# Reordering of the first feed-forward block's hidden products around the last attention steps, with separate release of the two halves' PSUM banks

A Trainium2 kernel in raw Bass, reviewed for correctness before it was run.

## The reference

~~~python
import numpy as np
import jax
import jax.numpy as jnp
def _softmax(x, axis=-1):
    return jax.nn.softmax(x, axis=axis)
def _gelu(x):
    return jax.nn.gelu(x, approximate=True)
def _silu(x):
    return jax.nn.silu(x)
def _sigmoid(x):
    return jax.nn.sigmoid(x)
def _layernorm(x, axis=-1, eps=1e-05):
    m = jnp.mean(x, axis=axis, keepdims=True)
    v = jnp.var(x, axis=axis, keepdims=True)
    return (x - m) / jnp.sqrt(v + eps)
def _scatter_add(tgt, idx, src, axis=0):
    return tgt.at[idx].add(src)
def _segment_sum(src, seg, n):
    return jax.ops.segment_sum(src, seg, n)
kernel_name = 'mk_xattn_ffn_d1_seqx_r4_818720'
def setup_inputs(seed: int=0):
    np.random.seed(seed)
    _w = jnp.asarray
    def _rec_inputs():
        import jax
        import jax.numpy as jnp
        _rk = jax.random.key(seed)
        x = -0.0003929 + 0.9999 * jax.random.normal(jax.random.fold_in(_rk, 1), (16, 128, 1024), jnp.float32)
        _lenS = 128 - jax.random.randint(jax.random.fold_in(_rk, 7), (16,), 0, max(1, 128 // 4) + 1, jnp.int32)
        _lenS2 = 128 - jax.random.randint(jax.random.fold_in(_rk, 8), (16,), 0, max(1, 128 // 4) + 1, jnp.int32)
        _ctx_4096P = jax.random.normal(jax.random.fold_in(_rk, 11), (16, 16, 1024), jnp.float32)
        _ctx_4096c = jax.random.dirichlet(jax.random.fold_in(_rk, 511), 0.3 * jnp.ones((16,), jnp.float32), (16, 128))
        _ctx_4096t = jnp.einsum('bsk,bkd->bsd', _ctx_4096c, _ctx_4096P)
        _ctx_4096t = _ctx_4096t * jax.lax.rsqrt(jnp.mean(jnp.square(_ctx_4096t)) + 1e-12) * 0.953939
        ctx_4096 = 2.81802e-05 + 1.00001 * (_ctx_4096t + 0.3 * jax.random.normal(jax.random.fold_in(_rk, 611), (16, 128, 1024), jnp.float32))
        _validS = jnp.arange(128)[None, :] < _lenS[:, None]
        _validS2 = jnp.arange(128)[None, :] < _lenS2[:, None]
        _causal = jnp.tril(jnp.ones((128, 128), dtype=bool))
        mask_SxS2_bk0 = jnp.logical_not(jnp.broadcast_to(_validS2[0:1, :], (128, 128)))
        return (x, ctx_4096, mask_SxS2_bk0)
    x, ctx_4096, mask_SxS2_bk0 = _rec_inputs()
    def _L0_xattn_setup():
        import jax, jax.numpy as jnp
        import numpy as np
        N_HEAD = 32
        D_MODEL = 1024
        N_KV_GROUPS = 8
        D_HEAD = D_MODEL // N_HEAD
        H_PER_G = N_HEAD // N_KV_GROUPS
        KV_DIM = N_KV_GROUPS * D_HEAD
        B, S = (2, 512)
        key = jax.random.key(seed)
        ks = jax.random.split(key, 8)
        q = jax.random.normal(ks[0], (B, S, D_MODEL), dtype=jnp.float32)
        k = jax.random.normal(ks[1], (B, S, D_MODEL), dtype=jnp.float32)
        v = jax.random.normal(ks[2], (B, S, D_MODEL), dtype=jnp.float32)
        mask = jnp.tril(jnp.ones((S, S), dtype=bool))
        w_q = jax.random.uniform(ks[3], (D_MODEL, D_MODEL), dtype=jnp.float32) * 0.02
        w_k = jax.random.uniform(ks[4], (KV_DIM, D_MODEL), dtype=jnp.float32) * 0.02
        w_v = jax.random.uniform(ks[5], (KV_DIM, D_MODEL), dtype=jnp.float32) * 0.02
        w_out = jax.random.uniform(ks[6], (D_MODEL, D_MODEL), dtype=jnp.float32) * 0.02
        return {'q': q, 'k': k, 'v': v, 'w_q': w_q, 'w_k': w_k, 'w_v': w_v, 'w_out': w_out, 'mask': mask}
    _L0_xattn_all = _L0_xattn_setup()
    _L0_xattn_in = {k: v for k, v in _L0_xattn_all.items() if k in ('w_q', 'w_k', 'w_v', 'w_out')}
    del _L0_xattn_all
    def _L0_ffn_setup():
        import jax, jax.numpy as jnp
        import numpy as np
        M = 1024
        K = 1024
        def _make_2to4_mask(key, shape):
            scores = jax.random.normal(key, shape)
            g = scores.reshape(shape[0], shape[1] // 4, 4)
            rank = jnp.argsort(jnp.argsort(-jnp.abs(g), axis=-1), axis=-1)
            return (rank < 2).reshape(shape).astype(jnp.float32)
        key = jax.random.key(seed)
        k_x, k_w12, k_b12, k_w3, k_b3, k_m = jax.random.split(key, 6)
        x = jax.random.normal(k_x, (4, 512, K), dtype=jnp.float32)
        w12_dense = jax.random.normal(k_w12, (2 * M, K), dtype=jnp.float32) * (1.0 / np.sqrt(K))
        mask12 = _make_2to4_mask(k_m, (2 * M, K))
        w12 = w12_dense * mask12
        b12 = jax.random.normal(k_b12, (2 * M,), dtype=jnp.float32) * 0.01
        w3 = jax.random.normal(k_w3, (M, M), dtype=jnp.float32) * (1.0 / np.sqrt(M))
        b3 = jax.random.normal(k_b3, (M,), dtype=jnp.float32) * 0.01
        return {'x': x, 'w12': w12, 'b12': b12, 'w3': w3, 'b3': b3}
    _L0_ffn_all = _L0_ffn_setup()
    _L0_ffn_in = {k: v for k, v in _L0_ffn_all.items() if k in ('w12', 'b12', 'w3', 'b3')}
    del _L0_ffn_all
    return {'x': x, 'ctx_4096': ctx_4096, 'mask_SxS2_bk0': mask_SxS2_bk0, 'L0_xattn_w_q': _L0_xattn_in['w_q'], 'L0_xattn_w_k': _L0_xattn_in['w_k'], 'L0_xattn_w_v': _L0_xattn_in['w_v'], 'L0_xattn_w_out': _L0_xattn_in['w_out'], 'L0_ffn_w12': _L0_ffn_in['w12'], 'L0_ffn_b12': _L0_ffn_in['b12'], 'L0_ffn_w3': _L0_ffn_in['w3'], 'L0_ffn_b3': _L0_ffn_in['b3']}
def reference(x, ctx_4096, mask_SxS2_bk0, L0_xattn_w_q, L0_xattn_w_k, L0_xattn_w_v, L0_xattn_w_out, L0_ffn_w12, L0_ffn_b12, L0_ffn_w3, L0_ffn_b3):
    import jax
    import jax.numpy as jnp
    def _L0_xattn_ref(q, k, v, w_q, w_k, w_v, w_out, mask):
        import jax, jax.numpy as jnp
        import numpy as np
        N_HEAD = 32
        D_MODEL = 1024
        N_KV_GROUPS = 8
        D_HEAD = D_MODEL // N_HEAD
        H_PER_G = N_HEAD // N_KV_GROUPS
        KV_DIM = N_KV_GROUPS * D_HEAD
        B, S = (2, 512)
        b, n, _ = q.shape
        s = k.shape[1]
        query = q @ w_q.T
        key = k @ w_k.T
        value = v @ w_v.T
        query = query.reshape(b, n, N_HEAD, D_HEAD).transpose(0, 2, 1, 3)
        query = query.reshape(b, N_KV_GROUPS, H_PER_G, n, D_HEAD)
        key = key.reshape(b, s, N_KV_GROUPS, D_HEAD).transpose(0, 2, 1, 3)
        value = value.reshape(b, s, N_KV_GROUPS, D_HEAD).transpose(0, 2, 1, 3)
        scores = jnp.einsum('bghnd,bgsd->bghns', query, key) / D_HEAD ** 0.5
        scores = jnp.where(mask, scores, jnp.finfo(scores.dtype).min)
        attention = jax.nn.softmax(scores, axis=-1)
        out = jnp.einsum('bghns,bgsd->bghnd', attention, value)
        out = out.transpose(0, 3, 1, 2, 4).reshape(b, n, D_MODEL)
        return out @ w_out.T
    def _L0_ffn_ref(x, w12, b12, w3, b3):
        import jax, jax.numpy as jnp
        import numpy as np
        M = 1024
        K = 1024
        def _make_2to4_mask(key, shape):
            scores = jax.random.normal(key, shape)
            g = scores.reshape(shape[0], shape[1] // 4, 4)
            rank = jnp.argsort(jnp.argsort(-jnp.abs(g), axis=-1), axis=-1)
            return (rank < 2).reshape(shape).astype(jnp.float32)
        x12 = jnp.einsum('bsk,mk->bsm', x, w12) + b12
        x1, x2 = jnp.split(x12, 2, axis=-1)
        x4 = jax.nn.silu(x1) * x2
        return jnp.einsum('bsm,nm->bsn', x4, w3) + b3
    x = x + _L0_xattn_ref(_layernorm(x, axis=-1), ctx_4096, ctx_4096, L0_xattn_w_q, L0_xattn_w_k, L0_xattn_w_v, L0_xattn_w_out, mask_SxS2_bk0)
    x = x + _L0_ffn_ref(_layernorm(x, axis=-1), L0_ffn_w12, L0_ffn_b12, L0_ffn_w3, L0_ffn_b3)
    return x
_drawn_inputs = setup_inputs
def setup_inputs(seed=0):
    import zlib
    import numpy as np
    out = dict(_drawn_inputs(seed))
    spreads = {}
    factors = {'L0_xattn_w_out': 2.855, 'L0_ffn_b12': 30.053, 'L0_ffn_b3': 21.992}
    for name, (base, spread) in spreads.items():
        noise = np.random.default_rng([zlib.crc32(name.encode()), seed]).standard_normal(out[name].shape)
        drawn = base * np.exp(spread * noise) if base else spread * noise
        out[name] = jnp.asarray(drawn.astype(out[name].dtype))
    for name, factor in factors.items():
        out[name] = (out[name] * factor).astype(out[name].dtype)
    return out
~~~

## The kernel before

This version passed the check below.

Parts that the change does not touch are left out, as marked.

~~~python
from contextlib import ExitStack
from itertools import accumulate
import concourse.bass as bass
from concourse import mybir
F32 = mybir.dt.float32
F16 = mybir.dt.float16
BF16 = mybir.dt.bfloat16
U32 = mybir.dt.uint32
U8 = mybir.dt.uint8
ALU = mybir.AluOpType
ACT = mybir.ActivationFunctionType
AX_X = mybir.AxisListType.X
P = 128
D = 1024
KC = D // P
SEQ = 128
HEADS, GROUPS, DH = 32, 8, 32
HPG = HEADS // GROUPS
KV = GROUPS * DH
TOK = 16 * SEQ
U = 2
AB = U * SEQ
NB = TOK // AB
FB = 512
NF = TOK // FB
FT = FB // P
M = D
MC = M // P
HALF = 512
EPS = 1e-5
VW = DH + 1
EXPONENT = 0x7F800000
MASKED = -(2.0 ** 100)
XN_SCALE = 2.0 ** 8
W_SCALE = 2.0 ** 13
Q_FACTOR = 2.0 ** -13 * DH ** -0.5
KV_FACTOR = 2.0 ** -20
C_SCORE = 2.0 ** -14
C_OUT = 2.0 ** -19
C_HID = 2.0 ** -21
C_FFN = 2.0 ** -26
STACKED = 16 * 3
NG = GROUPS * NB
RING = 11
STEPS = GROUPS
FIRST_Q = {0: 0, 1: 2, 2: 4}
FIRST_O = {3: 0, 4: 1, 5: 2, 6: 3}
SECOND_Q = {0: 1, 1: 3, 2: 5, 5: 6, 6: 7}
SECOND_K = {3: 0, 4: 1}
LAST = 7
H_AT = {0: 0, 1: 1, 2: 2, 7: 3, 8: 4, 9: 5, 10: 6}
H_LAST = (7,)
W12_ORDER = (0, 1, 2, 5, 3, 4, 6)
WO_ORDER = (3, 0, 1)
COL = {"q01": (0, 2), "q23": (2, 2), "q45": (4, 2), "q67": (6, 2), "kv": (8, 2), "o": (10, 4)}
COL.update({f"w{m}": (14 + m, 1) for m in range(MC)})
COL.update({f"w3{k}": (22 + k, 1) for k in range(4)})
COL.update({f"ctx{t}": (26 + t, 1) for t in range(NB)})
COL["b12"] = (26 + NB, 1)
COL["w_in"], COL["w_out"] = (14, 8), (22, 4)
NCOL = 27 + NB
W12_COL, W3_COL, CTX_COL = 14, 22, 26
SPREAD_EARLY = (1, 7)
# ... lines 64 to 81 left out
def dense_order():
    n = [("x", r, h) for r in range(2) for h in range(2)]
    n += [("turn", "q01"), ("spread", "q01"), ("turn", "q23"), ("q", 0, 0), ("spread", "q23"), ("q", 0, 1),
          ("turn", "ctx0"), ("spread", "ctx0"), ("turn", "q45"), ("q", 0, 2), ("spread", "q45"), ("q", 0, 3),
          ("turn", "q67"), ("q", 0, 4), ("spread", "q67"), ("q", 0, 5), ("turn", "kv"), ("q", 0, 6), ("spread", "kv"),
          ("q", 0, 7), ("turn", "ctx1"), ("k", 0, 0), ("spread", "ctx1"), ("k", 0, 1)]
    n += [("x", r, h) for r in range(2, 4) for h in range(2)] + [("v", 0, 0), ("v", 0, 1)]
    for t in range(1, NB + 1):
        for s in range(STEPS):
            g, name, (tile, tile2) = GROUPS * (t - 1) + s, top_at(t, s), x_tiles(t, s)
            if name:
                n.append(("turn", name))
            if t < NB and s in FIRST_Q:
                n.append(("q", t, FIRST_Q[s]))
            elif t >= 2 and s in FIRST_O:
                n.append(("o", t - 2, FIRST_O[s]))
            elif t < NB and s == LAST:
                n.append(("v", t, 0))
            if tile is not None:
                n += [("x", tile, 0), ("x", tile, 1)]
            if name and s in SPREAD_EARLY:
                n.append(("spread", name))
            if g >= 3:
                n.append(("a", g - 3))
            if t < NB and s in SECOND_Q:
                n.append(("q", t, SECOND_Q[s]))
            elif t < NB and s in SECOND_K:
                n.append(("k", t, SECOND_K[s]))
            elif t < NB and s == LAST:
                n.append(("v", t, 1))
            if tile2 is not None:
                n += [("x", tile2, 0), ("x", tile2, 1)]
            if t == NB and s in H_AT:
                n += [("h", 0, H_AT[s], k) for k in range(2)]
            if name and s not in SPREAD_EARLY:
                n.append(("spread", name))
    for s in (8, 9, 10):
        n += [("a", NG - 11 + s)] + [("h", 0, H_AT[s], k) for k in range(2)]
    n += [("o", NB - 1, q) for q in range(4)]
    n += [("h", 0, m, k) for m in H_LAST for k in range(2)]
    for f in range(NF):
        if f:
            n += [("h", f, m, k) for m in range(MC) for k in range(2)]
        n += [("y", f, q) for q in range(8)]
    return n
DENSE = {key: i for i, key in enumerate(dense_order())}
def done(*key):
    return DENSE[key] + 1
LOOK_AT = {2: "w{0}", 4: "w3{2}", 6: "w{1}"}
def look_at(t, s):
    return LOOK_AT[s].format(2 * (t - 2), 2 * (t - 2) + 1, t - 2) if 2 <= t < 6 and s in LOOK_AT else None
def max_order():
    n = ["ctx0", "ctx1"]
    for t in range(1, NB):
        for s in range(STEPS):
            if s == 5 and t < NB - 1:
                n.append(f"ctx{t + 1}")
            if look_at(t, s):
                n.append(look_at(t, s))
            if t == NB - 1 and s == 3:
                n.append("b12")
    return n
MAXIMA = max_order()
SPREADS = [key[1] for key in dense_order() if key[0] == "turn"]
HIGHS = [key for key in dense_order() if key[0] in ("x", "a", "q", "k", "v")]
# ... lines 147 to 155 left out
def xattn_ffn(nc, x, ctx_t, mask, wq_t, wk_t, wv_t, wo_t, w12_t, b12_t, w3_t, b3_row, out):
    x_rows = x.rearrange("(r p) d -> r p d", p=P)
    out_rows = out.rearrange("(r p) d -> r p d", p=P)
    x1_dram = nc.dram_tensor("x1_scratch", (TOK, D), F32, kind="Internal").ap()
    x1_rows = x1_dram.rearrange("(r p) d -> r p d", p=P)
    q_dram = nc.dram_tensor("q_scratch", (2, 2, 2, P, 4 * AB), F16, kind="Internal").ap()
    k_dram = nc.dram_tensor("k_scratch", (2, 2, 2, P, AB), F16, kind="Internal").ap()
    with ExitStack() as stack:
        def sb(name, shape, dt):
            return stack.enter_context(nc.sbuf_tensor(name, shape, dt))
        def sem(name):
            return stack.enter_context(nc.semaphore(name))
        KB = 512
# ... lines 169 to 190 left out
        temp = part(arena_in, 62, 2, F32)
        w12_in = [part(arena_in, 8 * m, 8, F32) for m in range(MC)]
        w12 = part(arena_in, 0, 64).rearrange("p (m i s c o) -> p m i s c o", m=MC, i=4, s=2, c=2)
        wo_in = [part(arena_out, 8 * k, 8, F32) for k in range(4)]
        wo = part(arena_out, 0, 32).rearrange("p (k i s c o) -> p k i s c o", k=4, i=4, s=2, c=2)
# ... lines 196 to 201 left out
        yn = [v.rearrange("p (s c n) -> p s c n", s=2, c=KC)
              for v in (part(arena_rows, 0, 16), part(arena_out, 16, 16))]
        hid = part(arena_rows, 16, 16).rearrange("p (s c n) -> p s c n", s=2, c=MC)
        b3_all = part(arena_rows, 32, 4, F32)
        q_part = part(arena_attn, 0, 8).rearrange("p (r s g n) -> p r s g n", r=2, s=2, g=4)
# ... lines 207 to 226 left out
        small = sb("small", [P, 192], F32)
        sizes = (("minus_half", 1), ("b12", 2 * MC), ("b2_scaled", MC), ("c_hid", MC), ("hid_scale", MC), ("c_ffn", 4),
                 ("bound", 8), ("w_es", 2 * NCOL), ("top", 2), ("pair", 2), ("diag", 16), ("ident2", 16),
                 ("out_base", 4), ("c_out", 4), ("stats", 12), ("moments", 4), ("var_scaled", 2), ("rstd", 2))
# ... lines 231 to 241 left out
        B_SCORE = [stack.enter_context(nc.psum_tensor(f"bank_score{r}", [P, U * HALF], F32)) for r in range(2)]
        B_AV = stack.enter_context(nc.psum_tensor("bank_av", [P, HALF], F32))
        B_DENSE = [stack.enter_context(nc.psum_tensor(f"bank_dense{r}", [P, HALF], F32)) for r in range(3)]
# ... lines 245 to 274 left out
        s_ctxload, s_ctx = sem("ctx_loaded"), sem("ctx_ready")
        s_dense, s_dhi, s_dread = sem("dense_done"), sem("dense_hi_done"), sem("dense_read")
        s_qw = [sem("q_spilled_0"), sem("q_spilled_1")]
        s_kw = [sem("k_spilled_0"), sem("k_spilled_1")]
# ... lines 279 to 290 left out
        s_yres, s_yresb = sem("y_res_loaded"), sem("y_res_with_b3")
        s_silu, s_gated, s_hhi, s_hid = sem("silu_done"), sem("gated_done"), sem("hid_hi_done"), sem("hid_ready")
        s_out = [sem(f"out_stored_{u}") for u in range(FT)]
        block = stack.enter_context(nc.Block())
        @block.sync
        def _(sp):
# ... lines 297 to 307 left out
            def turn_tile(r):
                n = r - 2 * NB - FT
                sp.wait_ge(s_rsplit, n + 1)
                if n >= FT:
                    sp.wait_ge(s_dense, done("h", n // FT - 1, MC - 1, 1))
                else:
                    sp.wait_ge(s_dense, done("o", NB - 1, 3))
# ... lines 315 to 320 left out
            def spill_q(t, half):
                if t >= 2:
                    sp.wait_ge(s_qst[half], STACKED * (t - 1))
                sp.wait_ge(s_dread, done("q", t, 4 * half + 3))
                sp.dma_start(q_dram[t % 2, half].rearrange("s p n -> p s n"),
                             q_part[:, half].rearrange("p s g n -> p s (g n)")).then_inc(s_qw[half], 16)
# ... lines 327 to 334 left out
            def spill_k(t, b):
                if t >= 2:
                    sp.wait_ge(s_kst[b], STACKED * (t - 1))
                sp.wait_ge(s_dread, done("k", t, b))
                sp.dma_start(k_dram[t % 2, b].rearrange("s p n -> p s n"), k_part[:, :, b]).then_inc(s_kw[b], 16)
            def stack_k(t, b):
# ... lines 341 to 359 left out
            def store_x1(b, u):
                sp.wait_ge(s_dread, done("o", b, 2 * u + 1))
                sp.dma_start(x1_rows[2 * b + u], x_res[:, u]).then_inc(s_x1[u], 16)
            def load_w12(m, *key):
# ... lines 364 to 395 left out
            for t in range(1, NB + 1):
                a = t - 1
                for s in range(STEPS):
# ... lines 399 to 441 left out
                    if t == NB and s == 0:
                        load_w12(4, "v", NB - 1, 1)
                        load_w12(6, "v", NB - 1, 1)
            turn_prob(NG - 1)
            load_x_res(NB - 1, 1)
            for k in range(2):
                sp.wait_ge(s_score, NG)
                sp.dma_start(w3_in[k], w3_t[k]).then_inc(s_w3load[k], 16)
            sp.wait_ge(s_plo, NG)
            sp.dma_start(late, w12_t[7]).then_inc(s_late, 16)
            for k in range(2, 4):
                sp.wait_ge(s_av, NG)
                sp.dma_start(w3_in[k], w3_t[k]).then_inc(s_w3load[k], 16)
            store_x1(NB - 1, 0)
# ... lines 456 to 461 left out
            for f in range(NF):
# ... lines 463 to 472 left out
                for u in range(FT):
                    sp.wait_ge(s_dread, done("y", f, FT + u))
                    sp.dma_start(out_rows[FT * f + u], y_res[:, u]).then_inc(s_out[u], 16)
                for u in range(FT):
# ... lines 477 to 480 left out
        def _(pool):
# ... lines 482 to 502 left out
            def split_ctx(t):
                pool.wait_ge(s_dread, done("spread", f"ctx{t}"))
                if t:
                    pool.wait_ge(s_dense, done("v", t - 1, 1))
                split_in_place(ctx_next, ctx, scale(f"ctx{t}"), "temp", s_ctx, 4 * t)
            def split_wo(n, k, pieces=range(4)):
                pool.wait_ge(s_dread, done("spread", "o"))
                split_in_place(wo_in[k] if k < 2 else wo_late[k - 2], wo[:, k], scale("o", k), "temp", s_wo, 4 * n, pieces)
            def split_w12(n, m, pieces=range(4)):
                pool.wait_ge(s_dread, done("spread", "w_in"))
                pool.wait_ge(s_w12load[m], 16)
                split_in_place(w12_in[m], w12[:, m], scale("w_in", m), "temp", s_w12, 4 * n, pieces)
            def split_w3(k):
                pool.wait_ge(s_dread, done("spread", "w_out"))
                pool.wait_ge(s_w3load[k], 16)
                split_in_place(w3_in[k], w3[:, k], scale("w_out", k), "late", s_w3, 4 * k)
# ... lines 519 to 563 left out
        def _(act):
# ... lines 565 to 571 left out
            def q_high(m):
                name = f"q{m // 2 * 2}{m // 2 * 2 + 1}"
                if m % 2 == 0:
                    act.wait_ge(s_dread, done("spread", name))
                act.activation(wq[:, m, 0].rearrange("p c o -> p (c o)"), q_in[m // 2][:, D * (m % 2):D * (m % 2) + D],
                               ACT.Copy, scale=scale(name, m % 2)).then_inc(s_whi, 1)
# ... lines 578 to 582 left out
            def o_high():
                act.wait_ge(s_dread, done("spread", "o"))
                act.activation(wo[:, 2, :, 0].rearrange("p i c o -> p i (c o)"),
                               wo_late[0].rearrange("p (i n) -> p i n", i=4), ACT.Copy, scale=scale("o", 2))\
# ... lines 587 to 595 left out
            def x_hi(r, h):
                act.wait_ge(s_dense, done("x", r, h))
                act.activation(turned_tile(r)[:, 0, 4 * h:4 * h + 4],
                               bank("x", r, h)[:, :].rearrange("p (c n) -> p c n", c=4), ACT.Copy).then_inc(s_dhi, 1)
            def attn_hi(g):
                act.wait_ge(s_dense, done("a", g))
                if g >= RING:
# ... lines 603 to 615 left out
            def v_hi(t, u):
# ... lines 617 to 619 left out
                act.activation(v_high[:, t % 2, u, :, 0:DH],
                               bank("v", t, u)[:, 0:KV].rearrange("p (g w) -> p g w", g=GROUPS), ACT.Copy,
                               scale=KV_FACTOR).then_inc(s_dhi, 1)
            def exps(g, u):
                if u == 0:
                    act.wait_ge(s_neg, g + 1)
# ... lines 626 to 632 left out
                ins.then_inc(s_exp, 1)
            def prob_hi(g):
                act.wait_ge(s_exp, 2 * g + 2)
                if g >= 2:
                    act.wait_ge(s_pturn[g % 2], 16 * (g // 2))
                act.activation(p_split[:, g % 2, :, 0], e[:, g % 2], ACT.Copy).then_inc(s_phi, 1)
            def silus(f, m):
                n = MC * f + m
                act.wait_ge(s_dense, done("h", f, m, 0))
                if n == 0:
# ... lines 643 to 647 left out
                act.activation(silu[:, m % 2], bank("h", f, m, 0)[:, :], ACT.Silu, bias=b12[:, m:m + 1],
                               scale=c_hid[:, m:m + 1]).then_inc(s_silu, 1)
            def hid_hi(f, m):
                act.wait_ge(s_gated, MC * f + m + 1)
                if f and m == 0:
                    act.wait_ge(s_dense, done("y", f - 1, 7))
                act.activation(hid[:, 0, m], gated[:, m % 2], ACT.Copy, scale=hid_scale[:, m:m + 1]).then_inc(s_hhi, 1)
            def late_hi():
                act.wait_ge(s_late, 16)
                act.wait_ge(s_w12, 28)
                act.wait_ge(s_dense, done("a", NG - 1))
                act.activation(w12[:, 7, :, 0].rearrange("p i c o -> p i (c o)"),
                               late.rearrange("p (i n) -> p i n", i=4), ACT.Copy, scale=scale("w_in", 7))\
# ... lines 661 to 688 left out
            q_hi(0, 6)
            act.wait_ge(s_dread, done("spread", "kv"))
            act.activation(wk[:, 0].rearrange("p c o -> p (c o)"), k_in, ACT.Copy, scale=scale("kv", 0)).then_inc(s_whi, 1)
            q_hi(0, 7)
            act.activation(wv[:, 0].rearrange("p c o -> p (c o)"), v_in, ACT.Copy, scale=scale("kv", 1)).then_inc(s_whi, 1)
            for k in range(2):
                o_sum(k)
            k_hi(0, 0)
            k_hi(0, 1)
            for r in range(2, 4):
                for h in range(2):
                    x_hi(r, h)
            for k in range(2, 4):
                o_sum(k)
            act.wait_ge(s_vinit, 1)
            v_hi(0, 0)
            v_hi(0, 1)
            for t in range(1, NB + 1):
                for s in range(STEPS):
                    g, (tile, tile2) = GROUPS * (t - 1) + s, x_tiles(t, s)
                    exps(g, 0)
                    if t < NB and s in FIRST_Q:
                        q_hi(t, FIRST_Q[s])
                    elif t < NB and s == LAST:
                        v_hi(t, 0)
                    if tile is not None:
                        x_hi(tile, 0)
                        x_hi(tile, 1)
                    if g >= 3:
                        attn_hi(g - 3)
                    exps(g, 1)
                    if t < NB and s in SECOND_Q:
                        q_hi(t, SECOND_Q[s])
                    elif t < NB and s in SECOND_K:
                        k_hi(t, SECOND_K[s])
                    elif t < NB and s == LAST:
                        v_hi(t, 1)
                    if tile2 is not None:
                        x_hi(tile2, 0)
                        x_hi(tile2, 1)
                    if t == NB and s in H_AT:
                        silus(0, H_AT[s])
                        hid_hi(0, H_AT[s])
                    prob_hi(g)
                    if t == 1 and s == 3:
                        o_high()
            attn_hi(NG - 3)
            silus(0, 4)
            attn_hi(NG - 2)
            hid_hi(0, 4)
            silus(0, 5)
            attn_hi(NG - 1)
            hid_hi(0, 5)
            silus(0, 6)
            hid_hi(0, 6)
            late_hi()
            for m in H_LAST:
                silus(0, m)
                hid_hi(0, m)
            for f in range(NF):
                if f:
                    for m in range(MC):
                        silus(f, m)
                        hid_hi(f, m)
                if f + 1 < NF:
                    for u in range(FT):
                        rows_hi(2 * NB + FT * (f + 1) + u)
        @block.tensor
        def _(pe):
            order = [0]
            def begin(*key):
                n = DENSE[key]
                assert n == order[0], (key, n, order[0])
                order[0] += 1
                if n >= 3:
                    pe.wait_ge(s_dread, n - 2)
                return bank(*key)
            def turn_top(name, count, signal):
# ... lines 767 to 797 left out
            def q_proj(t, m):
                if t == 0:
                    pe.wait_ge(s_wlo, m + 1)
                if m == 0:
                    pe.wait_ge(s_dread, done("x", 2 * t + 1, 1))
                dst = begin("q", t, m)
                product(dst[:, 0:AB], lambda s, c: wq[:, m, s, c], lambda s, c: xn[:, s, c])
# ... lines 805 to 835 left out
            def weigh(g):
                a, m = g // GROUPS, g % GROUPS
                pe.wait_ge(s_pturn[g % 2], 16 * (g // 2 + 1))
                if m == 0:
                    pe.wait_ge(s_dread, done("v", a, 1))
                if g:
                    pe.wait_ge(s_avread, g)
# ... lines 843 to 852 left out
            def out_proj(b, q):
                u, h = q // 2, q % 2
                if q == 0:
                    pe.wait_ge(s_dread, done("a", GROUPS * b + 7))
                if b == 0 and q == 0:
                    pe.wait_ge(s_wo, 12)
# ... lines 859 to 861 left out
                product(dst[:, :].rearrange("p (k o) -> p k o", k=2),
                        lambda s, c: attn_t[:, (GROUPS * b + c) % RING, s, P * u:P * u + P],
                        lambda s, c: wo[:, 2 * h:2 * h + 2, c // 2, s, c % 2])
            def hidden(f, m, k):
                if k == 0 and f == 0 and m < 7:
                    pe.wait_ge(s_w12, 4 * W12_ORDER.index(m) + 4)
                elif k == 0 and f == 0:
                    pe.wait_ge(s_wlo, 12)
                if m == 0 and k == 0 and f == 0:
                    pe.wait_ge(s_dread, done("x", 2 * NB + FT - 1, 1))
                elif m == 0 and k == 0:
                    for r in range(2):
# ... lines 874 to 877 left out
            def ffn_out(f, q):
# ... lines 879 to 881 left out
                if q == 0:
                    pe.wait_ge(s_hid, MC * f + MC - 1)
                def last_hidden(c):
                    if q == 0 and c == KC - 1:
                        pe.wait_ge(s_hid, MC * f + MC)
                dst = begin("y", f, q)
                product(dst[:, :].rearrange("p (k o) -> p k o", k=2), lambda s, c: hid[:, s, c, P * u:P * u + P],
# ... lines 889 to 922 left out
                v_proj(0, u)
            for t in range(1, NB + 1):
                for s in range(STEPS):
                    g, name, (tile, tile2) = GROUPS * (t - 1) + s, top_at(t, s), x_tiles(t, s)
                    scores(g)
                    if name == "o":
                        turn_top(name, 14, s_sum)
                    elif name:
                        turn_top(name, max_count(name), s_max)
                    if t < NB and s in FIRST_Q:
                        q_proj(t, FIRST_Q[s])
                    elif t >= 2 and s in FIRST_O:
                        out_proj(t - 2, FIRST_O[s])
                    elif t < NB and s == LAST:
                        v_proj(t, 0)
                    if tile is not None:
                        turn_x(tile, 0)
                        turn_x(tile, 1)
                    if name and s in SPREAD_EARLY:
                        spread_top(name)
                    if g >= 3:
                        turn_attn(g - 3)
                    if t < NB and s in SECOND_Q:
                        q_proj(t, SECOND_Q[s])
                    elif t < NB and s in SECOND_K:
                        k_proj(t, SECOND_K[s])
                    elif t < NB and s == LAST:
                        v_proj(t, 1)
                    if tile2 is not None:
                        turn_x(tile2, 0)
                        turn_x(tile2, 1)
                    if t == NB and s in H_AT:
                        hidden(0, H_AT[s], 0)
                        hidden(0, H_AT[s], 1)
                    if name and s not in SPREAD_EARLY:
                        spread_top(name)
                    if g >= 2:
                        weigh(g - 2)
            for s in (8, 9, 10):
                turn_attn(NG - 11 + s)
                hidden(0, H_AT[s], 0)
                if s < 10:
                    weigh(NG + s - 10)
                hidden(0, H_AT[s], 1)
            out_proj(NB - 1, 0)
            out_proj(NB - 1, 1)
            out_proj(NB - 1, 2)
            out_proj(NB - 1, 3)
            for m in H_LAST:
                for k in range(2):
                    hidden(0, m, k)
            for f in range(NF):
                if f:
                    for m in range(MC):
                        for k in range(2):
                            hidden(f, m, k)
                for q in range(8):
                    ffn_out(f, q)
        @block.vector
        def _(dve):
            links = [0]
# ... lines 984 to 987 left out
            def gather_top(name):
                k = COL[name][1]
                dve.wait_ge(s_dense, done("turn", name))
                ins = dve.tensor_reduce(top[0:k, 0:1], bank("turn", name)[0:k, 0:P], AX_X, ALU.max)
                ins.then_inc(s_dread, 1)
                dve.wait_ge(s_dread, done("turn", name))
                if name == "b12":
                    dve.tensor_copy(diag[0:1, 0:2, 0:1], top[0:1, 0:1].rearrange("p (a b) -> p a b", a=1)
# ... lines 996 to 1004 left out
            def take_top(name):
                k = COL[name][1]
                dve.wait_ge(s_dense, done("spread", name))
                dve.tensor_copy(w_es[:, :, col(name)], bank("spread", name)[:, 0:2 * k]
                                .rearrange("p (a b) -> p a b", a=2)).then_inc(s_dread, 1)
            def max_of(name, src, load, count, i=0):
                dve.wait_ge(load, count)
# ... lines 1012 to 1056 left out
            def x_lo(r, h):
                dst = turned_tile(r)
                dve.wait_ge(s_dhi, hi_count("x", r, h))
                dve.tensor_tensor(dst[:, 1, 4 * h:4 * h + 4], bank("x", r, h)[:, :].rearrange("p (c n) -> p c n", c=4),
                                  dst[:, 0, 4 * h:4 * h + 4], ALU.subtract).then_inc(s_dread, 1)
            def low(dst, src, factor, hi, key):
                dve.wait_ge(s_dhi, hi_count(*key))
                dve.scalar_tensor_tensor(out=dst, in0=src, scalar=factor, in1=hi, op0=ALU.mult, op1=ALU.subtract)\
                   .then_inc(s_dread, 1)
            def q_lo(t, m):
                low(q_part[:, m // 4, 1, m % 4], bank("q", t, m)[:, 0:AB], Q_FACTOR, q_part[:, m // 4, 0, m % 4],
# ... lines 1068 to 1086 left out
            def prob_lo(g):
                dve.wait_ge(s_phi, g + 1)
                dve.tensor_tensor(p_split[:, g % 2, :, 1], e[:, g % 2], p_split[:, g % 2, :, 0], ALU.subtract)\
                   .then_inc(s_plo, 1)
            def divide(g):
                av = B_AV[:, 0:VW * U * HPG].rearrange("p (h w) -> p h w", w=VW)
                dve.wait_ge(s_av, g + 1)
                dve.reciprocal(inv_sum[:, :].rearrange("p (h o) -> p h o", o=1), av[:, :, DH:DH + 1]).then_inc(s_inv, 1)
                dve.wait_ge(s_inv, g + 1)
                dve.tensor_tensor(attn.rearrange("p (h w) -> p h w", w=DH), av[:, :, 0:DH],
                                  inv_sum[:, :].rearrange("p (h o) -> p h o", o=1).broadcast_to([P, U * HPG, DH]),
                                  ALU.mult).then_inc(s_avread, 1)
            def attn_lo(g):
                dve.wait_ge(s_dhi, hi_count("a", g))
                dve.tensor_tensor(attn_t[:, g % RING, 1], bank("a", g)[:, 0:AB], attn_t[:, g % RING, 0], ALU.subtract)\
                   .then_inc(s_dread, 1)
            def output_scales(b):
                dve.tensor_scalar(c_out[:, :], out_base[:, :], w_es[:, 0, col(f"ctx{b}")], None, ALU.mult)\
                   .then_inc(s_cout, 1)
                dve.wait_ge(s_cout, b + 1)
            def residual(b, q):
                u, h = q // 2, q % 2
                if h == 0:
                    dve.wait_ge(s_xres[u], 16 * (b + 1))
                dve.wait_ge(s_dense, done("o", b, q))
                for n in range(2):
                    cols = x_res[:, u, HALF * h + 256 * n:HALF * h + 256 * n + 256]
                    ins = dve.scalar_tensor_tensor(out=cols, in0=bank("o", b, q)[:, 256 * n:256 * n + 256],
                                                   scalar=c_out[:, 2 * h + n:2 * h + n + 1], in1=cols,
                                                   op0=ALU.mult, op1=ALU.add)
                ins.then_inc(s_dread, 1)
            def gate(f, m):
                n = MC * f + m
                dve.wait_ge(s_dense, done("h", f, m, 1))
                dve.wait_ge(s_silu, n + 1)
                dve.scalar_tensor_tensor(out=gated[:, m % 2], in0=bank("h", f, m, 1)[:, :], scalar=b2_scaled[:, m:m + 1],
                                         in1=silu[:, m % 2], op0=ALU.add, op1=ALU.mult).then_inc(s_gated, 1)
                dve.wait_ge(s_gated, n + 1)
                dve.sem_inc(s_dread, 2)
            def hid_lo(f, m):
                dve.wait_ge(s_hhi, MC * f + m + 1)
                dve.scalar_tensor_tensor(out=hid[:, 1, m], in0=gated[:, m % 2], scalar=hid_scale[:, m:m + 1],
                                         in1=hid[:, 0, m], op0=ALU.mult, op1=ALU.subtract).then_inc(s_hid, 1)
            def ffn_factors():
                e12 = w_es[:, 0, W12_COL:W12_COL + MC]
                link(dve.tensor_scalar(c_hid[:, :], e12, C_HID, None, ALU.mult))
                link(dve.reciprocal(hid_scale[:, :], c_hid[:, :]))
                link(dve.tensor_tensor(b2_scaled[:, :], b12[:, MC:2 * MC], hid_scale[:, :], ALU.mult))
                link(dve.tensor_reduce(bound[:, 0:1], e12, AX_X, ALU.max))
                link(dve.tensor_scalar(bound[:, 7:8], bound[:, 0:1], 2.0 ** 11, None, ALU.mult))
                link(dve.tensor_tensor(bound[:, 3:4], bound[:, 7:8], w_es[:, 0, col("b12")], ALU.add))
                link(dve.tensor_tensor(bound[:, 4:5], bound[:, 3:4], bound[:, 3:4], ALU.mult))
                link(dve.tensor_scalar(bound[:, 5:6].bitcast(U32), bound[:, 4:5].bitcast(U32), EXPONENT, None,
                                       ALU.bitwise_and))
                link(dve.reciprocal(bound[:, 6:7], bound[:, 5:6]))
                dve.tensor_scalar(hid_scale[:, :], c_hid[:, :], bound[:, 6:7], W_SCALE, ALU.mult, ALU.mult)\
                   .then_inc(s_const, 1)
                dve.wait_ge(s_const, 1)
            def ffn_residual(f, q):
# ... lines 1146 to 1149 left out
                for k in range(2):
                    cols = y_res[:, u, HALF * h + 256 * k:HALF * h + 256 * k + 256]
                    ins = dve.scalar_tensor_tensor(out=cols, in0=bank("y", f, q)[:, 256 * k:256 * k + 256],
                                                   scalar=c_ffn[:, 2 * h + k:2 * h + k + 1], in1=cols,
                                                   op0=ALU.mult, op1=ALU.add)
                ins.then_inc(s_dread, 1)
            for r in range(2):
                row_stats(r)
# ... lines 1158 to 1209 left out
                link(dve.tensor_scalar(score_base[:, at:at + k], w_es[:, 0, at:at + k], w_es[:, 0, 8:9], C_SCORE,
                                       ALU.mult, ALU.mult))
            dve.wait_ge(s_mask, 16)
            dve.tensor_copy(ident_bf[:, :], ident[:, :]).then_inc(s_mbf, 1)
            dve.tensor_scalar(mask_bf[:, :], mask_u8[:, :], -1.0, -MASKED, ALU.add, ALU.mult).then_inc(s_mbf, 1)
            v_lo(0, 0)
            v_lo(0, 1)
            for t in range(1, NB + 1):
                a = t - 1
                block_scales(a)
                if t == 2:
                    link(dve.tensor_scalar(out_base[:, :], w_es[:, 0, col("o")], w_es[:, 0, 9:10], C_OUT,
                                           ALU.mult, ALU.mult))
                if t >= 2:
                    output_scales(t - 2)
                for s in range(STEPS):
                    g, name, (tile, tile2) = GROUPS * a + s, top_at(t, s), x_tiles(t, s)
                    if g >= 3:
                        divide(g - 3)
                    row_maxima(g)
                    if name:
                        gather_top(name)
                    if g >= 1:
                        prob_lo(g - 1)
                    if t < NB and s in FIRST_Q:
                        q_lo(t, FIRST_Q[s])
                    elif t >= 2 and s in FIRST_O:
                        residual(t - 2, FIRST_O[s])
                    elif t < NB and s == LAST:
                        v_lo(t, 0)
                    if tile is not None:
                        x_lo(tile, 0)
                        x_lo(tile, 1)
                    if name and s in SPREAD_EARLY:
                        take_top(name)
                    if g >= 3:
                        attn_lo(g - 3)
                    if t < NB - 1 and s == 5:
                        max_of(f"ctx{t + 1}", ctx_next, s_ctxload, 16 * t + 32)
                    if look_at(t, s):
                        max_of(look_at(t, s), look, s_look, look_count(look_at(t, s)))
                    if t == NB - 1 and s == 3:
                        max_of("b12", b12[:, :], s_b12, 16)
                    if t == 1 and s == 4:
                        o_low()
                    if t < NB - 1 and s in (4, 5):
                        normalise(2 * t + s - 2)
                    if t < NB - 1 and s in (2, 3):
                        row_stats(2 * t + s)
                    if t == NB - 1 and s in (1, 5):
                        row_stats(2 * NB + (s - 1) // 2)
                        row_stats(2 * NB + (s - 1) // 2 + 1)
                    if t == NB - 1 and s in (2, 6):
                        normalise(2 * NB + (s - 2) // 2)
                        normalise(2 * NB + (s - 2) // 2 + 1)
                    if t == NB - 1 and s == 6:
                        ffn_factors()
                    if t < NB and s in SECOND_Q:
                        q_lo(t, SECOND_Q[s])
                    elif t < NB and s in SECOND_K:
                        k_lo(t, SECOND_K[s])
                    elif t < NB and s == LAST:
                        v_lo(t, 1)
                    if tile2 is not None:
                        x_lo(tile2, 0)
                        x_lo(tile2, 1)
                    if t == NB and s in H_AT:
                        gate(0, H_AT[s])
                        hid_lo(0, H_AT[s])
                    if name and s not in SPREAD_EARLY:
                        take_top(name)
            divide(NG - 3)
            prob_lo(NG - 1)
            attn_lo(NG - 3)
            divide(NG - 2)
            gate(0, 4)
            attn_lo(NG - 2)
            hid_lo(0, 4)
            divide(NG - 1)
            gate(0, 5)
            attn_lo(NG - 1)
            hid_lo(0, 5)
            gate(0, 6)
            hid_lo(0, 6)
            output_scales(NB - 1)
            residual(NB - 1, 0)
            residual(NB - 1, 1)
            late_lo()
            residual(NB - 1, 2)
            residual(NB - 1, 3)
            dve.tensor_scalar(c_ffn[:, :], w_es[:, 0, W3_COL:W3_COL + 4], bound[:, 5:6], C_FFN, ALU.mult, ALU.mult)\
               .then_inc(s_const3, 1)
            dve.wait_ge(s_const3, 1)
            for m in H_LAST:
                gate(0, m)
                hid_lo(0, m)
            dve.wait_ge(s_b3, 16)
            dve.wait_ge(s_yres, 64)
            for u in range(FT):
                ins = dve.tensor_tensor(y_res[:, u], y_res[:, u], b3_all, ALU.add)
            ins.then_inc(s_yresb, 1)
            for f in range(NF):
                if f:
                    for m in range(MC):
                        gate(f, m)
                        hid_lo(f, m)
                for q in range(8):
                    r = 2 * NB + FT * (f + 1)
                    if f + 1 < NF and q in (0, 1, 3, 4):
                        row_stats(r + (q if q < 2 else q - 1))
                    if f + 1 < NF and q in (1, 2, 4, 5):
                        normalise(r + (q - 1 if q < 3 else q - 2))
                    if f + 1 < NF and q in (2, 3, 5, 6):
                        rows_lo(r + (q - 2 if q < 4 else q - 3))
                    ffn_residual(f, q)
_OUT = (16, 128, 1024)
def kernel(x, ctx_4096, mask_SxS2_bk0, L0_xattn_w_q, L0_xattn_w_k, L0_xattn_w_v, L0_xattn_w_out, L0_ffn_w12,
           L0_ffn_b12, L0_ffn_w3, L0_ffn_b3):
    import numpy as np
    import concourse.bacc as bacc
    from concourse.bass_utils import run_bass_kernel_spmd
    def cols(w, n):
        w = np.asarray(w)
        return np.ascontiguousarray(w.reshape(w.shape[0] // n, n, KC, P).transpose(0, 3, 2, 1))\
            .reshape(w.shape[0] // n, P, KC * n)
    w12 = np.asarray(L0_ffn_w12).reshape(2, MC, P, D).transpose(1, 0, 2, 3).reshape(2 * M, D)
    ctx = np.asarray(ctx_4096).reshape(NB, AB, KC, P).transpose(0, 3, 2, 1)
    arrays = {
# ... lines 1338 to 1344 left out
        "w12_t": cols(w12, 2 * P),
        "b12_t": np.ascontiguousarray(np.asarray(L0_ffn_b12).reshape(2 * MC, P).T),
        "w3_t": cols(L0_ffn_w3, 256),
        "b3_row": np.ascontiguousarray(np.asarray(L0_ffn_b3).reshape(1, D)),
    }
    nc = bacc.Bacc("TRN2", target_bir_lowering=False, num_devices=1)
    args = [nc.dram_tensor(name, a.shape, mybir.dt.from_np(a.dtype), kind="ExternalInput").ap()
            for name, a in arrays.items()]
    out = nc.dram_tensor("out", (TOK, D), F32, kind="ExternalOutput").ap()
# ... lines 1354 to 1357 left out
~~~

## The change

The version moves the first half of each hidden product ahead of the attention transpose in the final block. The SiLU on the scalar engine can then overlap the transpose and the second half. At steps 0, 1, 2 and 7 of the final block the split of the gated result into high and low parts moves to the following step. The two PSUM banks of a hidden product are now handed back separately: a new `first_half_read` releases the first as soon as the SiLU has read it, and `gate` releases the second.

~~~diff
--- before.py
+++ after.py
@@ -100,8 +100,10 @@
             if tile is not None:
                 n += [("x", tile, 0), ("x", tile, 1)]
             if name and s in SPREAD_EARLY:
                 n.append(("spread", name))
+            if t == NB and s in H_AT:
+                n.append(("h", 0, H_AT[s], 0))
             if g >= 3:
                 n.append(("a", g - 3))
             if t < NB and s in SECOND_Q:
                 n.append(("q", t, SECOND_Q[s]))
@@ -111,13 +113,13 @@
                 n.append(("v", t, 1))
             if tile2 is not None:
                 n += [("x", tile2, 0), ("x", tile2, 1)]
             if t == NB and s in H_AT:
-                n += [("h", 0, H_AT[s], k) for k in range(2)]
+                n.append(("h", 0, H_AT[s], 1))
             if name and s not in SPREAD_EARLY:
                 n.append(("spread", name))
     for s in (8, 9, 10):
-        n += [("a", NG - 11 + s)] + [("h", 0, H_AT[s], k) for k in range(2)]
+        n += [("h", 0, H_AT[s], 0), ("a", NG - 11 + s), ("h", 0, H_AT[s], 1)]
     n += [("o", NB - 1, q) for q in range(4)]
     n += [("h", 0, m, k) for m in H_LAST for k in range(2)]
     for f in range(NF):
         if f:
@@ -706,8 +708,16 @@
             for t in range(1, NB + 1):
                 for s in range(STEPS):
                     g, (tile, tile2) = GROUPS * (t - 1) + s, x_tiles(t, s)
                     exps(g, 0)
+                    if t == NB and s - 1 in H_AT:
+                        hid_hi(0, H_AT[s - 1])
+                    if t == NB and s in H_AT:
+                        exps(g, 1)
+                        prob_hi(g)
+                        silus(0, H_AT[s])
+                        attn_hi(g - 3)
+                        continue
                     if t < NB and s in FIRST_Q:
                         q_hi(t, FIRST_Q[s])
                     elif t < NB and s == LAST:
                         v_hi(t, 0)
@@ -725,23 +735,16 @@
                         v_hi(t, 1)
                     if tile2 is not None:
                         x_hi(tile2, 0)
                         x_hi(tile2, 1)
-                    if t == NB and s in H_AT:
-                        silus(0, H_AT[s])
-                        hid_hi(0, H_AT[s])
                     prob_hi(g)
                     if t == 1 and s == 3:
                         o_high()
-            attn_hi(NG - 3)
-            silus(0, 4)
-            attn_hi(NG - 2)
-            hid_hi(0, 4)
-            silus(0, 5)
-            attn_hi(NG - 1)
-            hid_hi(0, 5)
-            silus(0, 6)
-            hid_hi(0, 6)
+            hid_hi(0, 3)
+            for s in (8, 9, 10):
+                silus(0, H_AT[s])
+                attn_hi(NG - 11 + s)
+                hid_hi(0, H_AT[s])
             late_hi()
             for m in H_LAST:
                 silus(0, m)
                 hid_hi(0, m)
@@ -939,8 +942,10 @@
                         turn_x(tile, 0)
                         turn_x(tile, 1)
                     if name and s in SPREAD_EARLY:
                         spread_top(name)
+                    if t == NB and s in H_AT:
+                        hidden(0, H_AT[s], 0)
                     if g >= 3:
                         turn_attn(g - 3)
                     if t < NB and s in SECOND_Q:
                         q_proj(t, SECOND_Q[s])
@@ -951,17 +956,16 @@
                     if tile2 is not None:
                         turn_x(tile2, 0)
                         turn_x(tile2, 1)
                     if t == NB and s in H_AT:
-                        hidden(0, H_AT[s], 0)
                         hidden(0, H_AT[s], 1)
                     if name and s not in SPREAD_EARLY:
                         spread_top(name)
                     if g >= 2:
                         weigh(g - 2)
             for s in (8, 9, 10):
+                hidden(0, H_AT[s], 0)
                 turn_attn(NG - 11 + s)
-                hidden(0, H_AT[s], 0)
                 if s < 10:
                     weigh(NG + s - 10)
                 hidden(0, H_AT[s], 1)
             out_proj(NB - 1, 0)
@@ -1114,16 +1118,19 @@
                     ins = dve.scalar_tensor_tensor(out=cols, in0=bank("o", b, q)[:, 256 * n:256 * n + 256],
                                                    scalar=c_out[:, 2 * h + n:2 * h + n + 1], in1=cols,
                                                    op0=ALU.mult, op1=ALU.add)
                 ins.then_inc(s_dread, 1)
+            def first_half_read(f, m):
+                dve.wait_ge(s_silu, MC * f + m + 1)
+                dve.sem_inc(s_dread, 1)
             def gate(f, m):
                 n = MC * f + m
                 dve.wait_ge(s_dense, done("h", f, m, 1))
                 dve.wait_ge(s_silu, n + 1)
                 dve.scalar_tensor_tensor(out=gated[:, m % 2], in0=bank("h", f, m, 1)[:, :], scalar=b2_scaled[:, m:m + 1],
                                          in1=silu[:, m % 2], op0=ALU.add, op1=ALU.mult).then_inc(s_gated, 1)
                 dve.wait_ge(s_gated, n + 1)
-                dve.sem_inc(s_dread, 2)
+                dve.sem_inc(s_dread, 1)
             def hid_lo(f, m):
                 dve.wait_ge(s_hhi, MC * f + m + 1)
                 dve.scalar_tensor_tensor(out=hid[:, 1, m], in0=gated[:, m % 2], scalar=hid_scale[:, m:m + 1],
                                          in1=hid[:, 0, m], op0=ALU.mult, op1=ALU.subtract).then_inc(s_hid, 1)
@@ -1226,8 +1233,10 @@
                     g, name, (tile, tile2) = GROUPS * a + s, top_at(t, s), x_tiles(t, s)
                     if g >= 3:
                         divide(g - 3)
                     row_maxima(g)
+                    if t == NB and s - 1 in H_AT:
+                        hid_lo(0, H_AT[s - 1])
                     if name:
                         gather_top(name)
                     if g >= 1:
                         prob_lo(g - 1)
@@ -1241,8 +1250,10 @@
                         x_lo(tile, 0)
                         x_lo(tile, 1)
                     if name and s in SPREAD_EARLY:
                         take_top(name)
+                    if t == NB and s in H_AT:
+                        first_half_read(0, H_AT[s])
                     if g >= 3:
                         attn_lo(g - 3)
                     if t < NB - 1 and s == 5:
                         max_of(f"ctx{t + 1}", ctx_next, s_ctxload, 16 * t + 32)
@@ -1274,24 +1285,20 @@
                         x_lo(tile2, 0)
                         x_lo(tile2, 1)
                     if t == NB and s in H_AT:
                         gate(0, H_AT[s])
-                        hid_lo(0, H_AT[s])
                     if name and s not in SPREAD_EARLY:
                         take_top(name)
-            divide(NG - 3)
             prob_lo(NG - 1)
-            attn_lo(NG - 3)
-            divide(NG - 2)
-            gate(0, 4)
-            attn_lo(NG - 2)
-            hid_lo(0, 4)
-            divide(NG - 1)
-            gate(0, 5)
-            attn_lo(NG - 1)
-            hid_lo(0, 5)
-            gate(0, 6)
-            hid_lo(0, 6)
+            hid_lo(0, 3)
+            for s in (8, 9, 10):
+                divide(NG - 11 + s)
+                if s > 8:
+                    hid_lo(0, H_AT[s - 1])
+                first_half_read(0, H_AT[s])
+                attn_lo(NG - 11 + s)
+                gate(0, H_AT[s])
+            hid_lo(0, H_AT[10])
             output_scales(NB - 1)
             residual(NB - 1, 0)
             residual(NB - 1, 1)
             late_lo()
@@ -1300,8 +1307,9 @@
             dve.tensor_scalar(c_ffn[:, :], w_es[:, 0, W3_COL:W3_COL + 4], bound[:, 5:6], C_FFN, ALU.mult, ALU.mult)\
                .then_inc(s_const3, 1)
             dve.wait_ge(s_const3, 1)
             for m in H_LAST:
+                first_half_read(0, m)
                 gate(0, m)
                 hid_lo(0, m)
             dve.wait_ge(s_b3, 16)
             dve.wait_ge(s_yres, 64)
@@ -1310,8 +1318,9 @@
             ins.then_inc(s_yresb, 1)
             for f in range(NF):
                 if f:
                     for m in range(MC):
+                        first_half_read(f, m)
                         gate(f, m)
                         hid_lo(f, m)
                 for q in range(8):
                     r = 2 * NB + FT * (f + 1)
~~~

## The check

The check is the build for the chip, then a run in the instruction-level simulator with its race detector on. The run must end, and the outputs must be finite and agree with the reference within bounds. The ways it can end:

A. it passes
B. a data race: two accesses to the same memory (SBUF, PSUM or DRAM) that nothing orders, a PSUM bank conflict among them
C. a semaphore race: a wait that different increments can meet, or an increment or clear that is not ordered with a wait and can change what the wait sees
D. deadlock or hang: instructions wait on each other for ever, whether the build finds the cycle, the simulator stops, or the run times out
E. NaN or inf turns up in an output or on the way
F. wrong values: finite, but they differ from the reference by more than the check allows
G. a read of memory that was never written or still holds another tile's data, or an access out of bounds
H. the build refuses the kernel: no space, an operand or instruction that the hardware rules do not allow, or a check of the builder such as low-precision accumulation
I. the chip stops the program with an error

## The review, before the run

**Dense order against the engines.** `begin` waits for `s_dread >= n - 2`, so DVE must release items in `DENSE` order.
- Last-block H steps (s = 0, 1, 2, 7): the list gives h0, a, h1. PE runs `hidden(..,0)`, `turn_attn`, `hidden(..,1)`. DVE runs `first_half_read`, `attn_lo`, `gate`. These agree.
- Tail steps 8, 9 and 10 agree in the same way. `H_LAST` and f ≥ 1 give h0, h1, matched by `first_half_read`, `gate`.
- Two single increments replace `sem_inc(s_dread, 2)`, so the totals are unchanged.
- `HIGHS` keeps the order of the "a" entries. ACT still issues `attn_hi` 53, 54, 55, ..., 63 in order.

**The ACT `continue`.** It drops `x_hi`, `q_hi`, `k_hi` and `v_hi` in steps (8, 0/1/2/7). The q, k and v branches need t < NB, and the `FIRST_O` steps 3 to 6 are not in `H_AT`. `x_tiles(8, s)` is not shown. Tiles 18 and 19 are normalised at (7, 6), so turning them by (7, 7) fits. If one were turned as `tile2` of (8, 0), `hidden(0,0,0)` would hang on `done("x", 19, 1)`. This is unlikely.

**Cycles.**
- For m = 0 to 2, `hid_hi(m)` follows `exps(g,0)` of the next step and needs only the previous step's `gate`.
- For the same m, `hid_lo(m)` follows `row_maxima(g)`, which already feeds that exp.
- `prob_hi(g)` needs the turn of g-2, whose `prob_lo` is in DVE step g-1.
- In the tail, `weigh(62)` and `weigh(63)` precede the `divide` calls that need them.
- No cycle is visible.

**Buffers.** `gated[m % 2]` is rewritten by `gate(m+2)` only after `hid_lo(m)`, which waited for `s_hhi`. `silus(m+1)` follows `hid_hi(m)`, so the SiLU pair is also safe. `hid_lo` covers m = 0 to 7 once each. The h0 bank is released only after `s_silu`. The arithmetic is unchanged.

**The release itself.** `first_half_read` is `dve.wait_ge(s_silu, ...)` then `dve.sem_inc(s_dread, 1)`. The Trainium skill's "PSUM — Partial Sum Buffer" says semaphore ops run on the sequencer, which waits for dispatch of earlier engine work, not completion. A bare `sem_inc` can therefore overtake an earlier `then_inc(s_dread, 1)` on DVE. The old code always put `dve.wait_ge(s_gated, n + 1)` directly before it. Each new call site needs something equivalent:
- Last block and tail: `divide` waits on `s_inv`. No `s_dread` instruction lies between that wait and the release in H steps. Safe.
- m = 7, f = 0: `dve.wait_ge(s_const3, 1)` follows the last `residual`. Safe.
- f ≥ 1, m ≥ 1: the preceding `gate` waited on `s_gated`. Safe.
- f ≥ 1, m = 0: the preceding DVE instruction is the second half of `ffn_residual(f-1, 7)`, which carries `then_inc(s_dread, 1)`. No wait for its completion is visible.

**Numbers for the last case.** Let h(1,0,0) be item N, so y(0,5), y(0,6) and y(0,7) are N-3, N-2 and N-1. PE starts h(1,0,0) at `s_dread >= N-2`, which proves only y(0,5) read. `rows_lo` for the last tile runs at q = 6, before `ffn_residual(0, 6)`, so the turned rows prove no more. The SiLU therefore does not order the residual for y(0,7) before the `sem_inc`.

Value N can then be reached by either increment. The store `sp.wait_ge(s_dread, done("y", f, FT + u))` with u = 3 waits for exactly N. PE's `hidden(1,1,0)`, which reuses the bank of y(0,7), also waits for N. The same gap recurs at f = 2 and f = 3.

In real time h(1,0,0) and its SiLU take longer than the residual, so values should come out right. Only an ordering check would object. The doubt is whether the detector treats a sequencer increment as ordered after earlier engine completions on the same engine. The self-waits throughout this code suggest that it does not.

**Least trusted place:** `first_half_read(f, 0)` for f ≥ 1, straight after `ffn_residual(f-1, 7)`.

Chances: A 0.36, B 0.06, C 0.47, D 0.07, E 0.005, F 0.02, G 0.005, H 0.005, I 0.005.

Forecast: C

## The result

The version failed with a semaphore race.

~~~text
SemaphoreRace: DVE (I-13510) increments semaphore 153:dense_read from 290 to 291 and is not ordered after SP (I-706)'s wait for it >= 289, which can be met by DVE (I-13505) (incremented it to 289) and also by this update: on hardware the wait may pass after either.
~~~

## The repair

A later version passed the same check. Against the failing version:

~~~diff
--- before.py
+++ after.py
@@ -1115,18 +1115,19 @@
                 dve.wait_ge(s_dense, done("o", b, q))
                 for n in range(2):
                     cols = x_res[:, u, HALF * h + 256 * n:HALF * h + 256 * n + 256]
                     ins = dve.scalar_tensor_tensor(out=cols, in0=bank("o", b, q)[:, 256 * n:256 * n + 256],
                                                    scalar=c_out[:, 2 * h + n:2 * h + n + 1], in1=cols,
                                                    op0=ALU.mult, op1=ALU.add)
                 ins.then_inc(s_dread, 1)
             def first_half_read(f, m):
                 dve.wait_ge(s_silu, MC * f + m + 1)
+                dve.wait_ge(s_dread, done("h", f, m, 0) - 1)
                 dve.sem_inc(s_dread, 1)
             def gate(f, m):
                 n = MC * f + m
                 dve.wait_ge(s_dense, done("h", f, m, 1))
                 dve.wait_ge(s_silu, n + 1)
                 dve.scalar_tensor_tensor(out=gated[:, m % 2], in0=bank("h", f, m, 1)[:, :], scalar=b2_scaled[:, m:m + 1],
                                          in1=silu[:, m % 2], op0=ALU.add, op1=ALU.mult).then_inc(s_gated, 1)
                 dve.wait_ge(s_gated, n + 1)
                 dve.sem_inc(s_dread, 1)
~~~

## Why

**Which item the message names.** `DENSE` can be counted up to the second feed-forward block.
- The entries before the loop over `t` come to 34.
- In that loop there are 84 q, k and v entries (12 for each `t` from 1 to 7), 28 `o` entries and 61 `a` entries.
- It also holds 32 x halves (tiles 4 to 19), 20 turn and spread entries, and 8 `h` entries.
- That brings the total to 267. The 20 is inferred from ten remaining names (`o`, `ctx2` to `ctx7`, `w_in`, `w_out`, `b12`), because `top_at` is left out. The 32 is inferred as well, because `x_tiles` is left out.
- The tail steps add 9, the last `o` entries 4 and `H_LAST` 2, which gives 282. The eight `y` entries of f = 0 give 290.

So `done("y", 0, 6)` is 289, `done("y", 0, 7)` is 290 and `done("h", 1, 0, 0)` is 291. The update "from 290 to 291" is the `sem_inc` of `first_half_read(1, 0)`. The SP wait for 289 is the store `sp.wait_ge(s_dread, done("y", f, FT + u))` with f = 0 and u = 2.

The instruction numbers fit. From I-13505, the residual of y(0,6), to I-13510 there is room for one wait, the two residual instructions of y(0,7), the `s_silu` wait and the `sem_inc`.

**The fault.** The new helper was

`dve.wait_ge(s_silu, MC * f + m + 1)`
`dve.sem_inc(s_dread, 1)`

The bare increment belongs to the DVE sequencer. The residuals increment `s_dread` when they complete, through `ins.then_inc(s_dread, 1)`.

The only thing between the residual of y(0,7) and the `sem_inc` is the wait on `s_silu`. That SiLU follows the product h(1,0,0), item 290. PE starts that product at `s_dread >= n - 2`, which is 288. This proves that y(0,5) was read and says nothing of y(0,6) or y(0,7).

So three increments follow 288, and nothing fixes the place of the bare one among the two residuals' increments. If the bare one came first it would make 289, and SP could store `y_res[:, 2]` before the residual of y(0,6) was complete. The simulator's run took them in the usual order, but the detector saw that both updates can meet the wait.

The old code had no such place. `gate` ran a DVE instruction after the residuals, then `dve.wait_ge(s_gated, n + 1)`, and only then `dve.sem_inc(s_dread, 2)`.

**The repair.** The single added line `dve.wait_ge(s_dread, done("h", f, m, 0) - 1)` removes the fault. For h(1,0,0) it waits for 290, so both residuals have completed and incremented before the bare increment issues. The values 289 and 290 can then come only from the residuals. This is a real ordering, so it cures the fault and does not merely silence the check.

It cannot block for ever, because every earlier release stands earlier in DVE's order. The rest of the change stayed as it was: the reordered `DENSE`, the ACT `continue`, the delayed `hid_hi` and `hid_lo`, and the halved increment in `gate`. None of these caused the message.

**What is not settled.** The tool reported one pair. By the code the u = 3 store (wait for 290) and the same places at f = 2 and f = 3 are open too. PE's `begin` for h(1,0,1) also waits for 289. None of these was reported. Calling the new wait only where m = 0 and f ≥ 1 might be enough, not run.

## On a chip

It could do harm. The Trainium skill's page "PSUM — Partial Sum Buffer" says that a sequencer-only instruction waits for earlier engine work to be dispatched and not to complete, so an early increment would let SP store rows of `out` whose residual is not yet added, or let PE write a bank still being read. In practice the hidden product and its SiLU probably outlast the residuals, but that rests on timing alone, and no chip run or timing is shown.

## The review in hindsight

The forecast was right in letter and place. The deciding step was going through each call of `first_half_read` and asking what orders the `sem_inc` after the last `then_inc(s_dread, 1)`. That left f ≥ 1, m = 0, where "No wait for its completion is visible." The figures held too: PE's wait at N-2 "proves only y(0,5) read", with N = 290.

One detail was too narrow. The review named the u = 3 store, which waits for N. The tool named the wait for 289, which is N-1, the u = 2 store. The review's own figures already gave this: if only y(0,5) is proven, two residual increments are still open and the bare increment can make N-1 as well. By the same figures `begin` for h(1,0,1) also waits for N-1.

One closing was too firm. For the last block it said "No `s_dread` instruction lies between that wait and the release in H steps." Steps 1 and 7 are in both `H_AT` and `SPREAD_EARLY`, and `take_top(name)`, which ends in `then_inc(s_dread, 1)` with no wait, stands directly before `first_half_read`. It is harmless only if `top_at(8, s)` names nothing there, which needed saying as a condition.

## What to carry to other kernels

When one release is split in two, or a semaphore operation is moved to a new call site, check at every site what orders the bare increment after the last instruction that increments the same semaphore on completion. A wait on another engine's signal helps only if that signal depends on the completion in question, so follow it back and compare the value it proves with the value the waiters need. Count every increment still open at that point and test each wait value in the gap, not only the last. A wait on the semaphore's own previous count before a bare increment fixed the order here.
